# A change to a kernel

A Trainium2 kernel in Tile. Each change is traced through the code before it is run; then its result is given, and at the end why.

## The inputs

From the reference program:

~~~python
kernel_name = 'mk_sandwich_d1_jaxref_r4_2d3a0d'
~~~

The reference program's inputs, by name, type and shape:

~~~text
L0_attn_x: float32 [4, 1024, 512]
L0_attn_Wq: float32 [512, 512]
L0_attn_Wv: float32 [512, 512]
L0_attn_Wo: float32 [512, 512]
L0_attn_Wg: float32 [512, 512]
L0_attn_ln_gamma: float32 [512]
L0_attn_ln_beta: float32 [512]
L0_attn_beta: float32 [16]
L0_ffn_gate_w: float32 [512, 1536]
L0_ffn_up_w: float32 [512, 1536]
L0_ffn_down_w: float32 [1536, 512]
L0_ffn_gate_scale: float32 [1536]
L0_ffn_up_scale: float32 [1536]
L0_ffn_down_scale: float32 [512]
~~~

## The kernel

This version passes the check below. Parts that the changes do not touch are left out, as marked.

~~~python
import math
from contextlib import ExitStack
import concourse.bass as bass
import concourse.tile as tile
from concourse import mybir
from concourse.bass import ds, ts
from concourse.masks import make_identity
from concourse._compat import with_exitstack
F32 = mybir.dt.float32
I32 = mybir.dt.int32
F32R = mybir.dt.float32r
F8 = mybir.dt.float8e4
AF = mybir.ActivationFunctionType
ALU = mybir.AluOpType
P = 128
EPS = 1e-5
TINY = 2.0**-126
@with_exitstack
def retention_ffn_sandwich(
    ctx: ExitStack,
    tc: tile.TileContext,
    x: bass.AP,
# ... lines 23 to 37 left out
):
    nc = tc.nc
    NT, D = x.shape
    I = gate_w.shape[1]
    NC = D // P
    NI = I // P
    TB = 512
    NS = TB // P
    NB = NT // TB
    Q = 32
    NQ = P // Q
    const = ctx.enter_context(tc.tile_pool(name="const", bufs=1))
    wpool = ctx.enter_context(tc.tile_pool(name="weights", bufs=1))
    xpool = ctx.enter_context(tc.tile_pool(name="x", bufs=2 * NS))
    big = ctx.enter_context(tc.tile_pool(name="big", bufs=1))
    work = ctx.enter_context(tc.tile_pool(name="work", bufs=2))
    small = ctx.enter_context(tc.tile_pool(name="small", bufs=3))
    dram = ctx.enter_context(tc.tile_pool(name="dram", bufs=2 * NS, space=bass.MemoryType.DRAM))
    ps_a = ctx.enter_context(tc.tile_pool(name="ps_a", bufs=1, space=bass.MemoryType.PSUM))
    ps_f = ctx.enter_context(tc.tile_pool(name="ps_f", bufs=2, space=bass.MemoryType.PSUM))
    ps_d = ctx.enter_context(tc.tile_pool(name="ps_d", bufs=1, space=bass.MemoryType.PSUM))
    class InOrder:
        def __init__(self, engine):
            self.engine = engine
        def __getattr__(self, name):
            op = getattr(self.engine, name)
            return lambda *args, **kwargs: tc.keep_in_program_order(op(*args, **kwargs))
    pe, dve, act, pool, sp = (
        InOrder(e) for e in (nc.tensor, nc.vector, nc.scalar, nc.gpsimd, nc.sync)
    )
    def load_x(t, s, queues):
        xt = xpool.tile([P, D], F32, tag="x", name=f"x_{t}_{s}")
        w = D // len(queues)
        for h, queue in enumerate(queues):
            queue.dma_start(xt[:, ts(h, w)], x[ds(t * TB + s * P, P), ts(h, w)])
        return xt
    x_first = [load_x(0, s, [sp, act]) for s in range(NS)]
    def load_const(src, cols, name):
        t = const.tile([P, cols], F32, tag=name, name=name)
        act.dma_start(t, src)
        return t
    def load_square(src, name):
        w = wpool.tile([P, NC, D], F32, tag=name, name=name)
        v = src.rearrange("(c p) f -> p c f", p=P)
        for h in range(2):
            sp.dma_start(w[:, 2 * h : 2 * h + 2, :], v[:, 2 * h : 2 * h + 2, :])
        return w
    beta_sb = load_const(beta, NC, "beta_sb")
    wv_sb = load_square(wvT, "wv_sb")
    wq_sb = load_square(wqT, "wq_sb")
    gamma_sb = load_const(gamma, NC, "gamma_sb")
    lnb_sb = load_const(lnb, NC, "lnb_sb")
# ... lines 90 to 92 left out
    gate_sb = wpool.tile([P, NC, I], F32R, tag="gate_sb", name="gate_sb")
    up_sb = wpool.tile([P, NC, I], F32R, tag="up_sb", name="up_sb")
    down_sb = wpool.tile([P, NI, D], F32R, tag="down_sb", name="down_sb")
# ... lines 96 to 98 left out
    PW = 2 * NC * P
# ... lines 100 to 106 left out
    ident = const.tile([P, P], F32, tag="ident", name="ident")
    make_identity(nc, ident)
    mean_r = const.tile([P, P], F32R, tag="mean_r", name="mean_r")
    mean_w = mean_r.bitcast(F32)
    dve.memset(mean_w, 1.0 / D)
    eps_sb = const.tile([P, 1], F32, tag="eps_sb", name="eps_sb")
    dve.memset(eps_sb, EPS)
    neg_low = const.tile([P, 1], F32, tag="neg_low", name="neg_low")
    dve.memset(neg_low, -(2.0**-6))
    low_unit = const.tile([P, 1], F32, tag="low_unit", name="low_unit")
    dve.memset(low_unit, 1.5 * 2.0**14)
    neg_max = const.tile([P, 1], F32, tag="neg_max", name="neg_max")
    dve.memset(neg_max, -448.0)
    nhalf = const.tile([P, NS], F32, tag="nhalf", name="nhalf")
    dve.memset(nhalf, -0.5)
    carry = const.tile([P, NC], F32, tag="carry", name="carry")
    NF = 2 * NI
    over = const.tile([P, NF], F32, tag="over", name="over")
    total = const.tile([P, 1], F32, tag="total", name="total")
    lam = const.tile([P, NC], F32, tag="lam", name="lam")
    act.activation(lam[:, 0:1], eps_sb, AF.Exp)
    def decay():
        act.activation(lam, beta_sb, AF.Exp, scale=-math.log(2.0))
        dve.tensor_scalar(lam, lam, -1.0, 1.0, ALU.mult, ALU.add)
        dve.tensor_scalar(lam, lam, TINY, 1.0, ALU.max, ALU.min)
    def scratch(n):
        t = big.tile([P, 4, PW], F32, tag="x1n", name=f"scr_{n}", bufs=2)
        return [t[:, j, :] for j in range(4)]
    s0, s1 = scratch(0), scratch(1)
    s2 = work.tile([P, PW], F32, tag="xn", name="scr_2", bufs=1)
    NFIRST = 8
# ... lines 138 to 140 left out
    freed_by = [
        max((m for m in range(n) if places[n][0] in places[m]), default=None)
        for n in range(len(pieces))
    ]
    def as_dst(z, n):
        return z.rearrange("p (a b) -> p a b", a=pieces[n][0].shape[1])
    def load_piece(n):
        sp.dma_start(as_dst(parts[places[n][0]], n), pieces[n][1])
    def round_weights():
        def unit(n):
            w, c = (parts[k] for k in places[n])
            dve.tensor_scalar(c.bitcast(I32), w.bitcast(I32), 0x7F800000, None, ALU.bitwise_and)
            open_units.append((n, c))
        def finish(n):
            w, c = (parts[k] for k in places[n])
            if any(m == n for m, _ in open_units):
                units()
            dve.tensor_tensor(w, w, c, ALU.add)
            yield
            dve.tensor_tensor(pieces[n][0], as_dst(w, n), as_dst(c, n), ALU.subtract)
            for m in range(n + 1, len(pieces)):
                if freed_by[m] == n:
                    load_piece(m)
            yield
        unit(0)
        yield
        for n in range(len(pieces)):
            if n + 1 < len(pieces):
                unit(n + 1)
                yield
            yield from finish(n)
    open_units = []
    rounding = round_weights()
    def units():
        while open_units:
            _, c = open_units.pop(0)
            act.activation(c, c, AF.Relu, bias=neg_low)
            act.activation(c, c, AF.Identity, scale=1.5 * 2.0**20, bias=low_unit)
    def rounds(n, now=True):
        for _ in range(n):
            next(rounding, None)
            if now:
                units()
    def find_over():
        k = 0
        for j in range(4):
            for w in (gate_sb, up_sb, down_sb):
                v = w[:, ts(j, NI // 4), :] if w is down_sb else w[:, :, ts(j, I // 4)]
                for sign in (1.0, -1.0):
                    tag = "ret" if k >= 6 else "xn"
                    seen = work.tile(list(v.shape), F8, tag=tag, name=f"seen_{k}", bufs=2 if k >= 6 else 1)
                    act.activation(
                        seen, v.bitcast(F32), AF.Relu, bias=neg_max, scale=sign,
                        accum_out=over[:, k : k + 1], saturate=False,
                    )
                    k += 1
                    yield
    search = find_over()
    def pass_over():
        dve.reduce_sum(total, over, mybir.AxisListType.X)
        po = ps_tile("over_all")
        pe.matmul(po[:, :1], mean_w, total, start=True, stop=True)
        dve.tensor_scalar(total, po[:, :1], 3e38, 3e38, ALU.mult, ALU.mult)
        dve.tensor_scalar(total, total, 0.0, None, ALU.mult)
        dve.tensor_scalar(ds_sb, ds_sb, total, None, ALU.add)
    def stats(src, mv):
        st = small.tile([P, 6], F32, tag="st", name="st")
        dve.bn_stats(st, src)
        dve.bn_aggr(mv, st)
    def rstd_in_place(var, n):
        pool.tensor_scalar(var, var, EPS, 1.0, ALU.add, ALU.mult)
        pool.tensor_tensor(var, var, nhalf[:, :n], ALU.pow)
    def moments(src):
        mv = small.tile([P, 2], F32, tag="mv", name="mv")
        stats(src, mv)
        rstd_in_place(mv[:, 1:2], 1)
        return mv
    def center_scale(dst, src, mv):
        dve.tensor_scalar(dst, src, mv[:, 0:1], mv[:, 1:2], ALU.subtract, ALU.mult)
    def shift_scale(dst, src, mv):
        nb = small.tile([P, 1], F32, tag="nb", name="nb", bufs=1)
        act.activation(nb, mv[:, 0:1], AF.Identity, scale=-1.0)
        act.activation(nb, nb, AF.Identity, scale=mv[:, 1:2])
        act.activation(dst, src, AF.Identity, bias=nb, scale=mv[:, 1:2])
    def project(po, w, col, parts, tokens=slice(None)):
        out = po.rearrange("p (g j) -> p g j", j=Q) if len(parts[0].shape) == 4 else po
        for c in range(NC):
            for h, part in enumerate(parts):
                pe.matmul(
                    out[:, tokens], w[:, c, ts(col, P)], part[:, c, tokens],
                    start=(c == 0 and h == 0), stop=(c == NC - 1 and h == len(parts) - 1),
                )
    homes = {"pa0": ps_a, "pa1": ps_a, "pf": ps_f, "pd0": ps_d, "pd1": ps_d, "pd2": ps_d, "pd3": ps_d}
    pa_turn = [1]
    def ps_tile(name, home="pa"):
        if home == "pa":
            pa_turn[0] = 1 - pa_turn[0]
            home = f"pa{pa_turn[0]}"
        elif home[:2] == "pa":
            pa_turn[0] = int(home[2])
        return homes[home].tile([P, TB], F32, tag=home, name=name)
    def turn(src, name, home="pa"):
        pt = ps_tile(name, home).rearrange("p (c j) -> p c j", c=NC)
        for c in range(NC):
            pe.transpose(pt[:, c, :], src[:, ts(c, P)], ident)
        return pt
    def turn_by_blocks(dst, src, tag, name):
        t = work.tile([P, NQ, NC, Q], F32, tag=tag, name=name)
        dve.transpose(t, src.rearrange("p (c a i) -> p a c i", c=NC, a=NQ))
        m = dram.tile([P, NQ, NC, Q], F32, tag="turn", name=f"m{name}", bufs=2)
        for b in range(NQ):
            sp.dma_start(
                m[:, b].rearrange("(a i) c j -> i a (c j)", a=NQ),
                t[ts(b, Q)].rearrange("i a c j -> i a (c j)"),
            )
        sp.dma_start(dst, m)
    FAST = 3
    H = TB // 2
    order = [("v", j) for j in (1, 6, 2, 7, 4, 5, 3)]
    order += [("q", j) for j in (1, 6, 2, 7, 4, 5, 3)]
    order += [("g", j) for j in (1, 2, 6, 7, 4, 5, 3)]
    banks = {"v": {1: 0, 6: 1, 5: 0}, "q": {1: 1, 6: 0, 5: 1}, "g": {1: 0, 6: 0, 5: 1}}
    squares = {"v": (wvT, wv_sb), "q": (wqT, wq_sb), "g": (wgT, lambda: wg_sb)}
    operands = {}
    def weight_sums():
        for k, (src, w) in squares.items():
            w = w() if callable(w) else w
            v = src.rearrange("(c p) f -> p c f", p=P)
            a11, a12, a21, a22 = (w[:, i : i + 2, o : o + H] for o in (0, H) for i in (0, 2))
            operands[k] = {1: v[:, 0:2, 0:H], 2: v[:, 2:4, 0:H], 4: v[:, 2:4, H:D]}
            done = {}
            for j, x, y, op in (
                (5, a21, a22, ALU.add), (6, 5, a11, ALU.subtract),
                (7, a11, a21, ALU.subtract), (3, a12, 6, ALU.subtract),
            ):
                t = work.tile([P, D], F32, tag="tok", name=f"sum_{k}{j}", bufs=4)
                done[j] = t.rearrange("p (c f) -> p c f", c=2)
                x, y = (done[o] if isinstance(o, int) else o for o in (x, y))
                dve.tensor_tensor(done[j], x, y, op)
                operands[k][j] = dram.tile([P, 2, H], F32, tag=f"sum_{k}{j}", name=f"dsum_{k}{j}", bufs=1)
                sp.dma_start(operands[k][j], done[j])
                yield
    sums = weight_sums()
    RING = 4
    total_products = len(order) * (NB - FAST)
    fetched = [0]
    def fetch_weights():
        n = fetched[0]
        if n < total_products:
            k, j = order[n % len(order)]
            sp.dma_start(w_ring[:, n % RING], operands[k][j])
            fetched[0] += 1
    class Retention:
        def __init__(self, t, xt=None):
            self.t = t
            self.xt = xt or [load_x(t, s, [sp]) for s in range(NS)]
            self.mv = small.tile([P, NS, 2], F32, tag="mv4", name=f"mv4_{t}", bufs=2)
            self.pv, self.pq, self.pg, self.ret, self.g = {}, {}, {}, {}, {}
            self.po, self.mvo, self.x1n, self.ptx, self.kept = {}, {}, {}, {}, {}
            self.center = shift_scale if t < 2 else center_scale
            self.fast = t >= FAST
            self.made = 0
        def stats(self, s):
            stats(self.xt[s], self.mv[:, s, :])
        def rstd(self, s=None):
            if s is None:
                rstd_in_place(self.mv[:, :, 1], NS)
            else:
                rstd_in_place(self.mv[:, s, 1:2], 1)
        def new_xnT(self):
            self.xnT = big.tile([P, TB // Q, NC, Q], F32, tag="xnT", name=f"xnT_{self.t}")
            self.by_chunk = self.xnT.rearrange("p g c j -> p c g j")
        def shift(self):
            mean, rstd = self.mv[:, :, 0], self.mv[:, :, 1]
            pool.tensor_scalar(mean, mean, -1.0, 1.0, ALU.mult, ALU.mult)
            pool.tensor_tensor(mean, mean, rstd, ALU.mult)
        def norm_x(self, s, shifted=False):
            if self.t < 3:
                xn = work.tile([P, D], F32, tag="tok", name=f"xn_{self.t}_{s}", bufs=4)
            else:
                self.pair = work.tile([P, 2, D], F32, tag="xn", name=f"xn_{self.t}_{s}", bufs=1)
                xn = self.pair[:, 0, :]
            if shifted:
                mean, rstd = self.mv[:, s, 0:1], self.mv[:, s, 1:2]
                act.activation(xn, self.xt[s], AF.Identity, bias=mean, scale=rstd)
            else:
                center_scale(xn, self.xt[s], self.mv[:, s, :])
            self.x1n[s] = xn
        def turn_x(self, s, home="pa"):
            self.ptx[s] = turn(self.x1n.pop(s), f"ptx_{self.t}_{s}", home)
        def keep_x(self, s, copy=act.copy):
            copy(self.by_chunk[:, :, ts(s, NQ)], self.ptx.pop(s).rearrange("p c (b j) -> p c b j", j=Q))
        def send_x(self, s):
            if s == 0:
                self.m = dram.tile([TB, D], F32, tag="turn_x", name=f"mx_{self.t}", bufs=2)
            if self.t < 3:
                sq = work.tile([P, D], F32, tag="ret", name=f"xs_{self.t}_{s}")
            else:
                sq = self.pair[:, 1, :]
            dve.transpose(
                sq.rearrange("p (a c j) -> p a c j", a=NQ, c=NC),
                self.x1n.pop(s).rearrange("p (c a i) -> p a c i", c=NC, a=NQ),
            )
            sp.dma_start(self.m[ts(s, P), :], sq)
        def fetch_x(self):
            for a in range(NQ):
                sp.dma_start(
                    self.xnT[ts(a, Q)].rearrange("p g c j -> p g (c j)"),
                    self.m[:, ts(a, P)].rearrange("(g i) f -> i g f", i=Q),
                )
        def input_sums(self, *which):
            x = self.by_chunk
            b11, b12, b21, b22 = (
                x[:, i : i + 2, g : g + TB // Q // 2, :] for i in (0, 2) for g in (0, TB // Q // 2)
            )
            ts_ = [t_sums[:, k].rearrange("p c (g j) -> p c g j", j=Q) for k in range(4)]
            self.right = {1: b11, 2: b21, 3: b22, 5: ts_[0], 6: ts_[1], 7: ts_[2], 4: ts_[3]}
            ops = {1: (ts_[0], b12, b11), 2: (ts_[1], b22, ts_[0]), 3: (ts_[2], b22, b12), 4: (ts_[3], b21, ts_[1])}
            for k in which:
                dst, x, y = ops[k]
                pool.tensor_tensor(dst, x, y, ALU.subtract)
        def products(self, n=1):
            for _ in range(n):
                self.product()
        def product(self):
            k, j = order[self.made]
            n = (self.t - FAST) * len(order) + self.made
            self.made += 1
            w = w_ring[:, n % RING]
            if j in (1, 6, 5):
                bank = ps_tile(f"p{k}{j}_{self.t}", f"pa{banks[k][j]}").rearrange("p (c f) -> p c f", c=2)
                if j == 6:
                    self.bank_b = bank
                else:
                    self.bank_a = bank
            bank = self.bank_b if j in (6, 7, 4) else self.bank_a
            for o in range(2):
                out_ = bank[:, o]
                if len(self.right[j].shape) == 4:
                    out_ = out_.rearrange("p (g j) -> p g j", j=Q)
                for c in range(2):
                    pe.matmul(
                        out_, w[:, c, ts(o, P)], self.right[j][:, c],
                        start=(j in (1, 6, 5) and o == 0 and c == 0), stop=True,
                        skip_group_check=True,
                    )
            fetch_weights()
            c12, p1, s167 = (mids[:, m] for m in (1, 2, 3))
            if j == 1:
                act.copy(p1, bank)
            elif j == 6:
                dve.tensor_tensor(c12, bank, p1, ALU.add)
            elif j == 7:
                dve.tensor_tensor(s167, bank, p1, ALU.add)
            elif j == 2:
                self.take(k, 0, 0, bank)
            elif j == 4:
                dve.tensor_tensor(p1, bank, p1, ALU.add)
                self.take(k, 1, 0, p1)
            elif j == 5:
                dve.tensor_tensor(s167, bank, s167, ALU.add)
                self.take(k, 1, 1, s167)
            else:
                dve.tensor_tensor(c12, bank, c12, ALU.add)
                self.take(k, 0, 1, c12)
        def take(self, k, o, h, src):
            if k == "v":
                if o == h == 0:
                    self.y = big.tile([P, NC, TB], F32, tag="y", name=f"y_{self.t}")
                first = (self.t * TB) % seq == 0
                for c in (2 * o, 2 * o + 1):
# ... lines 412 to 415 left out
                    dve.tensor_tensor_scan(
                        self.y[:, c, ts(h, H)], lam[:, c : c + 1].to_broadcast([P, H]),
                        src[:, c - 2 * o], start, ALU.mult, ALU.add,
                    )
                if h:
                    dve.tensor_copy(carry[:, ts(o, 2)], self.y[:, ts(o, 2), TB - 1])
            elif k == "q":
                y = self.y[:, ts(o, 2), ts(h, H)]
                dve.tensor_tensor(y, src, y, ALU.mult)
                if o == h == 0:
                    self.sum = work.tile([P, TB], F32, tag="rstd", name=f"ysum_{self.t}", bufs=1)
                to = self.sum[:, ts(h, H)]
                if o == h:
                    pool.tensor_tensor(to, y[:, 0], y[:, 1], ALU.add)
                else:
                    pool.tensor_tensor(to, to, y[:, 0], ALU.add)
                    pool.tensor_tensor(to, to, y[:, 1], ALU.add)
            else:
                act.activation(mids[:, 2 * o + h], src, AF.Silu)
        def v(self, c, home="pa", tokens=slice(None)):
            if c not in self.pv:
                self.pv[c] = ps_tile(f"pv_{self.t}_{c}", home)
            project(self.pv[c], wv_sb, c, [self.by_chunk], tokens)
        def scan(self, c):
            home = big if self.t == 1 and c > 1 else work
            tag, bufs = ("fuse", 3) if home is big else ("ret", 2)
            self.ret[c] = ret = home.tile([P, TB], F32, tag=tag, name=f"ret_{self.t}_{c}", bufs=bufs)
            first = (self.t * TB) % seq == 0
            dve.tensor_tensor_scan(
                ret,
                lam[:, c : c + 1].to_broadcast([P, TB]),
                self.pv.pop(c),
                0.0 if first else carry[:, c : c + 1],
                ALU.mult,
                ALU.add,
            )
            dve.tensor_copy(carry[:, c : c + 1], ret[:, TB - 1 : TB])
        def q(self, c, home="pa", tokens=slice(None)):
            if c not in self.pq:
                self.pq[c] = ps_tile(f"pq_{self.t}_{c}", home)
            project(self.pq[c], wq_sb, c, [self.by_chunk], tokens)
        def y_of(self, c):
            if c == 0:
                self.y = big.tile([P, NC, TB], F32, tag="y", name=f"y_{self.t}")
                self.sum = work.tile([P, TB], F32, tag="rstd", name=f"ysum_{self.t}", bufs=1)
            y = self.y
            dve.tensor_tensor(y[:, c, :], self.pq.pop(c), self.ret.pop(c), ALU.mult)
            if c == 1:
                pool.tensor_tensor(self.sum, y[:, 0, :], y[:, 1, :], ALU.add)
            elif c > 1:
                pool.tensor_tensor(self.sum, self.sum, y[:, c, :], ALU.add)
        def halves(self):
            self.hi, self.lo = (
                work.tile([P, TB], F32R, tag="ret", name=f"half_{self.t}") for _ in range(2)
            )
            act.copy(self.hi, self.sum)
            dve.tensor_tensor(self.lo, self.sum, self.hi, ALU.subtract)
        def average(self, dst):
            if self.t == 0:
                pe.matmul(dst, mean_w, self.sum, start=True, stop=True)
            else:
                pe.matmul(dst, mean_r, self.hi, start=True, stop=False)
                pe.matmul(dst, mean_r, self.lo, start=False, stop=True)
        def mean(self):
            self.mu = ps_tile(f"mu_{self.t}", "pa1" if self.fast else "pa")
            self.average(self.mu)
        def center_y(self):
            y = self.y
            self.sum = work.tile([P, TB], F32, tag="rstd", name=f"sqsum_{self.t}", bufs=1)
            for c in range(NC):
                dve.tensor_tensor(y[:, c, :], y[:, c, :], self.mu, ALU.subtract)
                if c == 0:
                    act.activation(self.sum, y[:, 0, :], AF.Square)
                else:
                    sq = work.tile([P, TB], F32, tag="ret", name=f"sq_{self.t}_{c}")
                    act.activation(sq, y[:, c, :], AF.Square)
                    pool.tensor_tensor(self.sum, self.sum, sq, ALU.add)
        def var(self):
            var = ps_tile(f"var_{self.t}", "pa1" if self.fast else "pa")
            self.average(var)
            self.sum = work.tile([P, TB], F32, tag="rstd", name=f"rstd_{self.t}", bufs=1)
            act.activation(self.sum, var, AF.Sqrt, bias=eps_sb)
        def rstd_y(self):
            dve.reciprocal(self.sum, self.sum)
        def gate(self, c, home="pa"):
            self.pg[c] = ps_tile(f"pg_{self.t}_{c}", home)
            project(self.pg[c], wg_sb, c, [self.by_chunk])
        def silu(self, c):
            home = big if self.t == 0 and c == 3 else work
            tag = "fuse" if home is big else "sg"
            self.g[c] = home.tile([P, TB], F32, tag=tag, name=f"g_{self.t}_{c}", bufs=3)
            act.activation(self.g[c], self.pg.pop(c), AF.Silu)
        def g_of(self, c, home="pa"):
            self.gate(c, home)
            self.silu(c)
        def scale_y(self, c):
            y = self.y
            dve.scalar_tensor_tensor(
                y[:, c, :], y[:, c, :], gamma_sb[:, c : c + 1], self.sum, ALU.mult, ALU.mult
            )
        def gate_y(self, c):
            y = self.y[:, c, :]
            if self.fast:
                y = y.rearrange("p (h f) -> p h f", h=2)
                g = mids[:, 2 * (c // 2) : 2 * (c // 2) + 2, c % 2, :]
            else:
                g = self.g.pop(c)
            dve.scalar_tensor_tensor(y, y, lnb_sb[:, c : c + 1], g, ALU.add, ALU.mult)
        def z(self, c):
            self.scale_y(c)
            self.gate_y(c)
        def o(self, s, home="pa"):
            self.po[s] = ps_tile(f"po_{self.t}_{s}", home)
            for c in range(NC):
                pe.matmul(
                    self.po[s], self.y[:, c, ts(s, P)], wo_sb[:, c, :],
                    start=(c == 0), stop=(c == NC - 1),
                )
        def o_moments(self, s):
            self.mvo[s] = moments(self.po[s])
        def x1_of(self, s):
            self.x1n[s] = work.tile([P, D], F32, tag="tok", name=f"x1n_{self.t}_{s}", bufs=4)
            self.center(self.x1n[s], self.po.pop(s), self.mvo[s])
            pool.tensor_tensor(self.xt[s], self.xt[s], self.x1n[s], ALU.add)
            self.kept[s] = dram.tile([P, D], F32, tag="kept", name=f"kept_{self.t}_{s}")
            sp.dma_start(self.kept[s], self.xt[s])
        def x1_moments(self, s):
            self.mvo[s] = moments(self.xt[s])
        def x1n_of(self, s):
            self.center(self.x1n[s], self.xt[s], self.mvo.pop(s))
        def new_x1nT(self):
            self.x1nT = big.tile(
                [P, 2, NC, TB], F32R, tag="x1n", name=f"x1nT_{self.t}", bufs=2
            )
            self.pt = {}
        def turn_x1n(self, s, home="pa"):
            self.pt[s] = turn(self.x1n.pop(s), f"pt1_{self.t}_{s}", home)
        def move_x1n(self, s):
            x1n = self.x1n.pop(s)
            dst = x1n.rearrange("p (b c j) -> p b c j", b=NQ, c=NC)
            turn_by_blocks(dst, x1n, "ret", f"xs1_{self.t}_{s}")
            self.pt[s] = dst.rearrange("p b c j -> p c b j")
        def part(self, h, s):
            part = self.x1nT[:, h, :, ts(s, P)]
            if len(self.pt[s].shape) == 4:
                part = part.rearrange("p c (b j) -> p c b j", j=Q)
            return part
        def upper_of(self, s):
            act.copy(self.part(0, s), self.pt[s])
        def rest_of(self, s):
            dve.tensor_tensor(self.part(1, s), self.pt[s], self.part(0, s), ALU.subtract)
            self.pt.pop(s)
    class Ffn:
        def __init__(self, a):
            self.t, self.kept = a.t, a.kept
            self.parts = [a.x1nT[:, 0], a.x1nT[:, 1]]
            self.f, self.g = {}, {}
            self.last = self.t == NB - 1
            self.lag = 4 if self.last else 2
            if self.last:
                self.more = [
                    big.tile([P, 2, 2, TB], F32R, tag=tag, name=f"more_{tag}") for tag in ("xnT", "y")
                ]
        def gate(self, i):
            pg = ps_f.tile([P, TB], F32, tag="pf", name=f"pfg_{self.t}_{i}")
            project(pg, gate_sb, i, self.parts)
            self.g[i] = work.tile([P, TB], F32, tag="sg", name=f"gate_{self.t}_{i}", bufs=3)
            act.activation(self.g[i], pg, AF.Silu, scale=gs_sb[:, i : i + 1])
        def up(self, i):
            self.pu = ps_f.tile([P, TB], F32, tag="pf", name=f"pfu_{self.t}_{i}")
            project(self.pu, up_sb, i, self.parts)
        def fuse(self, i):
            g = self.g[i]
            dve.scalar_tensor_tensor(g, self.pu, us_sb[:, i : i + 1], g, ALU.mult, ALU.mult)
            k = i % 7
            if self.last and k > 2:
                f = self.more[(k - 3) // 2][:, (k - 3) % 2, :, :]
            else:
                f = big.tile([P, 2, TB], F32R, tag="fuse", name=f"fuse_{self.t}_{i}", bufs=3)
            act.copy(f[:, 0, :], g)
            self.f[i] = f
        def rest(self, i):
            f = self.f[i]
            dve.tensor_tensor(f[:, 1, :], self.g.pop(i), f[:, 0, :], ALU.subtract)
        def sums(self):
            self.pds = [ps_tile(f"pd_{self.t}_{s}", f"pd{s}") for s in range(NS)]
        def down(self, i, tokens=None):
            f = self.f[i]
            for s in range(NS) if tokens is None else tokens:
                for h in range(2):
                    pe.matmul(
                        self.pds[s], f[:, h, ts(s, P)], down_sb[:, i, :],
                        start=(i == 0 and h == 0), stop=(i == NI - 1 and h == 1),
                    )
        def fetch(self):
            self.x1 = []
            for s in range(NS):
                x1 = xpool.tile([P, D], F32, tag="x", name=f"x1_{self.t}_{s}")
                sp.dma_start(x1, self.kept[s])
                self.x1.append(x1)
            self.d = [None] * NS
            self.mv = small.tile([P, NS, 2], F32, tag="mv4", name=f"mvd_{self.t}", bufs=2)
        def scale(self, s):
            self.d[s] = work.tile([P, D], F32, tag="tok", name=f"d_{self.t}_{s}", bufs=4)
            dve.tensor_tensor(self.d[s], self.pds[s], ds_sb, ALU.mult)
        def stats(self, s):
            stats(self.d[s], self.mv[:, s, :])
        def rstd(self, s=None):
            if s is None:
                rstd_in_place(self.mv[:, :, 1], NS)
            else:
                rstd_in_place(self.mv[:, s, 1:2], 1)
        def shift(self):
            mean, rstd = self.mv[:, :, 0], self.mv[:, :, 1]
            pool.tensor_scalar(mean, mean, -1.0, 1.0, ALU.mult, ALU.mult)
            pool.tensor_tensor(mean, mean, rstd, ALU.mult)
        def norm_shifted(self, s):
            mean, rstd = self.mv[:, s, 0:1], self.mv[:, s, 1:2]
            act.activation(self.d[s], self.d[s], AF.Identity, bias=mean, scale=rstd)
        def rstd_by_root(self, s):
            var = self.mv[:, s, 1:2]
            act.activation(var, var, AF.Sqrt, bias=eps_sb)
            dve.reciprocal(var, var)
        def norm(self, s, center=center_scale):
            center(self.d[s], self.d[s], self.mv[:, s, :])
        def add(self, s, engine=pool):
            if engine is dve and s == NS - 1:
                return self.add_halves(s)
            engine.tensor_tensor(self.d[s], self.d[s], self.x1[s], ALU.add)
            if self.t == 0:
                late[s] = dram.tile([P, D], F32, tag="late", name=f"late_{s}", bufs=NS)
                sp.dma_start(late[s], self.d[s])
            else:
                self.store(s)
        def add_halves(self, s):
            for h, queue in enumerate((sp, act)):
                cols = ts(h, D // 2)
                dve.tensor_tensor(self.d[s][:, cols], self.d[s][:, cols], self.x1[s][:, cols], ALU.add)
                queue.dma_start(out[ds(self.t * TB + s * P, P), cols], self.d[s][:, cols])
        def store(self, s):
            sp.dma_start(out[ds(self.t * TB + s * P, P), :], self.d[s])
    late = {}
    def fetch_late():
        for s in range(NS):
            d = work.tile([P, D], F32, tag="tok", name=f"late_{s}", bufs=4)
            sp.dma_start(d, late[s])
            late[s] = d
    def store_late():
        for s in range(NS):
            act.activation(late[s], late[s], AF.Identity, bias=total)
            sp.dma_start(out[ds(s * P, P), :], late[s])
    def warm(n):
        for _ in range(n):
            pe.matmul(idle, mean_w, mean_w, start=True, stop=True)
    idle = ps_d.tile([P, P], F32, tag="pd0", name="idle")
    for n in range(4):
        load_piece(n)
    wg_sb = load_square(wgT, "wg_sb")
    a = Retention(0, x_first)
    a.new_xnT()
    warm(14)
    early, later = slice(0, TB // Q // 2), slice(TB // Q // 2, TB // Q)
    a.stats(0)
    a.rstd(0)
    for s in range(NS):
        if s + 1 < NS:
            a.stats(s + 1)
            a.rstd(s + 1)
        a.norm_x(s)
        a.turn_x(s)
        a.keep_x(s)
# ... lines 687 to 696 left out
    a.v(0, "pf", later)
    a.scan(0)
    rounds(2)
    a.v(1, "pf", later)
    a.scan(1)
    a.q(0)
    a.y_of(0)
    rounds(2)
    a.q(1)
    a.y_of(1)
    rounds(2)
    a.v(2, "pf")
    a.scan(2)
    rounds(2)
    a.q(2)
    a.y_of(2)
    rounds(2)
    a.v(3, "pf")
    a.scan(3)
    rounds(1)
    b.stats(0)
    a.q(3)
    a.y_of(3)
    for s in range(1, NS):
        b.stats(s)
    b.rstd()
    b.shift()
    a.g_of(0, "pf")
    a.mean()
    a.center_y()
    a.g_of(1, "pf")
    for s in range(NS):
        b.norm_x(s, True)
    rounds(6, now=False)
    a.gate(2, "pf")
    b.new_xnT()
# ... lines 733 to 748 left out
    b.v(1, "pf")
    b.scan(0)
    b.v(2)
    b.scan(1)
    rounds(3)
    b.v(3, "pf")
    b.scan(2)
    rounds(1)
    b.scan(3)
    a.o(0, "pd0")
    a.o_moments(0)
    rounds(1)
    a.x1_of(0)
    a.o(1, "pd1")
# ... lines 763 to 789 left out
    a.rest_of(1)
    b.y_of(0)
    a.rest_of(2)
    rounds(3, now=False)
    a.turn_x1n(3)
    a.upper_of(3)
    b.q(2, "pd0", early)
    units()
    a.rest_of(3)
    b.y_of(1)
    look = [2, 2, 2, 0, 1, 3, 3, 3, 2, 2, 2, 2]
    l = None
    for t in range(NB):
        f, n = Ffn(a), None
        fast = b is not None and b.fast
        for i in range(NI):
            if t > 0 and (t > 1 or i):
                (f if i else l).rest((i - 1) % NI)
            if t == 0 and i == 0:
                n = Retention(2)
                rounds(3, now=False)
            if l and i == 0:
                l.fetch()
            if l and i == 2:
                for s in range(NS if b else NS // 2):
                    l.scale(s)
            if l and not b and i == 3:
                for s in range(NS // 2, NS):
                    l.scale(s)
            if l and b and not fast and i == 3:
                l.norm(0)
                l.add(0)
                l.norm(1)
                l.add(1)
            if l and not b and i in (6, 7):
                for s in range(2 * i - 12, 2 * i - 10):
                    l.norm(s)
                    l.add(s)
            if fast and i == 3:
                l.stats(3)
                l.rstd()
                l.shift()
            if n and i == 6 and t > 0:
                n.stats(2)
                n.stats(3)
                n.rstd()
                if n.fast:
                    n.shift()
            if b and not fast and i == 5:
                b.z(0)
            if b and i >= 8:
                b.x1_moments(i - 8)
            f.gate(i)
            if t == 0 and i in (5, 6):
                n.norm_x(2 * i - 10, True)
                n.norm_x(2 * i - 9, True)
            for _ in range(look[i] // 2 if t == 1 else 0):
                next(search)
            if fast and i in (0, 1, 2, 3, 4, 5, 6):
                b.product()
            if fast and i == 2:
                l.stats(0)
            if fast and i == 4:
                l.norm_shifted(2)
                l.norm_shifted(3)
            if fast and i == 6:
                b.gate_y(2)
                b.gate_y(3)
            if b and t == 0 and i < 2:
                b.q(i + 2, tokens=slice(None) if i else later)
                b.y_of(i + 2)
            if b and not fast and t > 0 and i < 3:
                b.v(i + 1)
                b.scan(i + 1)
            if l and b and not fast and i == 2:
                l.stats(0)
                l.stats(1)
            if b and not fast and i == 3:
                b.halves()
                units()
                if t == 0:
                    rounds(3, now=False)
                b.g_of(0)
                b.mean()
                b.center_y()
                if t == 0:
                    n.stats(3)
                    n.rstd()
                    n.shift()
            if b and not fast and i == 4:
                b.halves()
                if t == 0:
                    rounds(3, now=False)
                b.g_of(1)
                b.var()
            if b and not fast and i == 5:
                b.g_of(2)
                b.z(1)
            if b and not fast and i == 6:
                b.g_of(3)
                b.z(2)
                if t == 0:
                    b.z(3)
            if b and 7 <= i <= 10:
                b.o(i - 7)
            if b and i == 8:
                b.new_x1nT()
            if b and i >= 8:
                b.x1n_of(i - 8)
            if b and 8 <= i < 11:
                b.move_x1n(i - 8)
            if b and i >= 9:
                b.upper_of(i - 9)
            if b and 7 <= i <= 10:
                b.o_moments(i - 7)
            if n and n.fast and i == 11:
                n.input_sums(1, 2)
            units()
            f.up(i)
            f.fuse(i)
            if b and not fast and i == 4:
                b.rstd_y()
            if n and i == 11:
                if n.fast:
                    n.products(2)
                else:
                    n.v(0)
                    n.scan(0)
                b.turn_x1n(3, "pf")
                b.upper_of(3)
            if fast and i < 6:
                b.product()
            if fast and i == 2:
                l.stats(1)
            if fast and i == 3:
                b.halves()
                l.norm_shifted(0)
                l.norm_shifted(1)
                l.add(0)
# ... lines 929 to 939 left out
            if t == 0:
                if i < 8 and i != 3:
                    rounds(3, now=False)
                f.rest(i)
                if i < 3:
                    n.stats(i)
            for _ in range((look[i] + 1) // 2 if t == 1 else 0):
                next(search)
            if l and b and not fast and i == 2:
                l.stats(2)
                l.stats(3)
                l.rstd()
            if l and not b and i in (4, 5):
                l.stats(2 * i - 8)
                l.stats(2 * i - 7)
                if i == 5:
                    l.rstd()
            if l and b and not fast and i == 3:
                l.norm(2)
                l.add(2)
                l.norm(3)
                l.add(3)
            if b and not fast and t > 0 and i < 3:
                b.q(i + 1)
                b.y_of(i + 1)
            if b and not fast and i == 6 and t > 0:
                b.z(3)
            if n and i == 5 and t == 1:
                n.stats(0)
                n.stats(1)
            if n and i == 6:
                n.new_xnT()
            if b and 7 <= i <= 10:
                b.x1_of(i - 7)
            if b and i >= 9:
                b.rest_of(i - 9)
            if n and t > 0 and 6 <= i <= 9:
                n.norm_x(i - 6, n.fast)
                n.send_x(i - 6)
            if t == 0 and i in (5, 6):
                n.send_x(2 * i - 10)
                n.send_x(2 * i - 9)
            if n and i == (9 if t else 7):
                n.fetch_x()
            if b and n and i == 11:
                b.rest_of(3)
            if n and i == 11:
                if n.fast:
                    n.product()
                    n.input_sums(3, 4)
                else:
                    n.q(0)
                    n.y_of(0)
            if i == f.lag:
                f.sums()
            if f.lag <= i < (NI if b else NI - 1):
                f.down(i - f.lag)
            elif l and i < 2 and (b or i == 0):
                l.down(NI - 2 + i if b else NI - 1)
            if b and not n and i == 11:
                b.turn_x1n(3)
                b.upper_of(3)
                b.rest_of(3)
                f.down(NI - 2)
            if fast and i < 3:
                b.product()
            if fast and i == 2:
                l.stats(2)
            if fast and i == 3:
                b.mean()
                b.center_y()
            if fast and i == 4:
                b.product()
                b.var()
                b.rstd_y()
            if n and n.fast and i == 11:
                n.product()
            if n and t > 1 and i == 5:
                n.stats(0)
                n.stats(1)
            if t == 1 and i < 2:
                for _ in range(6):
                    next(sums, None)
            if t == 1 and i == 6:
                t_sums = wpool.tile([P, 4, 2, H], F32, tag="wv_sb", name="t_sums")
                w_ring = wpool.tile([P, RING, 2, H], F32, tag="wq_sb", name="w_ring")
                mids = wpool.tile([P, 4, 2, H], F32, tag="wg_sb", name="mids")
                for _ in range(RING):
                    fetch_weights()
            if b and i == 4 and 0 < t < NB - 2:
                n = Retention(t + 2)
            if t == 2 and i == 1:
                pass_over()
            if t == 2 and i == 4:
                fetch_late()
            if t == 2 and i == 5:
                store_late()
        l, a, b = f, b, n
    l.fetch()
# ... lines 1039 to 1050 left out
    for s in range(NS):
        l.scale(s)
        l.stats(s)
        l.rstd_by_root(s)
        if s < NS - 1:
            l.norm(s, shift_scale)
    for s in range(NS - 1):
        l.add(s, dve)
    l.norm(3)
    l.add(3, dve)
def kernel(**inputs):
# ... lines 1062 to 1064 left out
    def given(name):
        return _np.asarray(inputs[name])
    def by_partition(a):
        return a.reshape(-1, P).T
    x = given("L0_attn_x")
    B, L, D = x.shape
    beta = given("L0_attn_beta")
    laid = {
        "x": x.reshape(B * L, D),
        "wqT": given("L0_attn_Wq").T,
        "wvT": given("L0_attn_Wv").T,
        "woT": given("L0_attn_Wo").T,
        "wgT": given("L0_attn_Wg").T,
        "gamma": by_partition(given("L0_attn_ln_gamma")),
        "lnb": by_partition(given("L0_attn_ln_beta")),
# ... lines 1080 to 1086 left out
    }
    nc = _bacc.Bacc("TRN2", target_bir_lowering=False, num_devices=1)
    arrays, args = {}, []
    for name, a in laid.items():
        a = _np.ascontiguousarray(a)
        arrays[f"in_{name}"] = a
        args.append(nc.dram_tensor(f"in_{name}", a.shape, mybir.dt.from_np(a.dtype), kind="ExternalInput").ap())
    out = nc.dram_tensor("out_0", (B * L, D), F32, kind="ExternalOutput").ap()
    with tile.TileContext(nc) as tc:
        retention_ffn_sandwich(tc, *args, out, L)
    r = _run(nc, [arrays], core_ids=[0])
    return r.results[0]["out_0"].reshape(B, L, D)
~~~

## The check

Each version is built for the chip and then run in the instruction-level simulator with its race detector on. The run must end, and the outputs must be finite and agree with the reference within bounds. A version can fail by a data race, a semaphore race, a deadlock, NaN or inf, wrong values, a read of memory that it has not written, or a refusal by the build. The simulator fills memory that was never written with NaN and refuses most reads of bytes that still belong to an earlier tile. Tile gives a tile its slot at its first write; tiles of one tag take their slots in the order in which the code first writes them, while other ready work may be reordered; a deadlock over slots is found when the kernel is built.

## Change 1, to the kernel above

~~~diff
--- before.py
+++ after.py
@@ -198,11 +198,15 @@
     search = find_over()
     def pass_over():
         dve.reduce_sum(total, over, mybir.AxisListType.X)
+        yield
         po = ps_tile("over_all")
         pe.matmul(po[:, :1], mean_w, total, start=True, stop=True)
+        yield
         dve.tensor_scalar(total, po[:, :1], 3e38, 3e38, ALU.mult, ALU.mult)
         dve.tensor_scalar(total, total, 0.0, None, ALU.mult)
         dve.tensor_scalar(ds_sb, ds_sb, total, None, ALU.add)
+        yield
+    passing = pass_over()
     def stats(src, mv):
         st = small.tile([P, 6], F32, tag="st", name="st")
         dve.bn_stats(st, src)
@@ -254,33 +258,33 @@
                 t[ts(b, Q)].rearrange("i a c j -> i a (c j)"),
             )
         sp.dma_start(dst, m)
-    FAST = 3
+    FAST = 2
     H = TB // 2
     order = [("v", j) for j in (1, 6, 2, 7, 4, 5, 3)]
     order += [("q", j) for j in (1, 6, 2, 7, 4, 5, 3)]
     order += [("g", j) for j in (1, 2, 6, 7, 4, 5, 3)]
     banks = {"v": {1: 0, 6: 1, 5: 0}, "q": {1: 1, 6: 0, 5: 1}, "g": {1: 0, 6: 0, 5: 1}}
-    squares = {"v": (wvT, wv_sb), "q": (wqT, wq_sb), "g": (wgT, lambda: wg_sb)}
+    squares = {"v": (wvT, wv_sb), "q": (wqT, wq_sb)}
     operands = {}
-    def weight_sums():
-        for k, (src, w) in squares.items():
-            w = w() if callable(w) else w
-            v = src.rearrange("(c p) f -> p c f", p=P)
-            a11, a12, a21, a22 = (w[:, i : i + 2, o : o + H] for o in (0, H) for i in (0, 2))
-            operands[k] = {1: v[:, 0:2, 0:H], 2: v[:, 2:4, 0:H], 4: v[:, 2:4, H:D]}
-            done = {}
-            for j, x, y, op in (
-                (5, a21, a22, ALU.add), (6, 5, a11, ALU.subtract),
-                (7, a11, a21, ALU.subtract), (3, a12, 6, ALU.subtract),
-            ):
-                t = work.tile([P, D], F32, tag="tok", name=f"sum_{k}{j}", bufs=4)
-                done[j] = t.rearrange("p (c f) -> p c f", c=2)
-                x, y = (done[o] if isinstance(o, int) else o for o in (x, y))
-                dve.tensor_tensor(done[j], x, y, op)
-                operands[k][j] = dram.tile([P, 2, H], F32, tag=f"sum_{k}{j}", name=f"dsum_{k}{j}", bufs=1)
-                sp.dma_start(operands[k][j], done[j])
-                yield
-    sums = weight_sums()
+    def weight_sums(k):
+        src, w = squares[k]
+        v = src.rearrange("(c p) f -> p c f", p=P)
+        a11, a12, a21, a22 = (w[:, i : i + 2, o : o + H] for o in (0, H) for i in (0, 2))
+        operands[k] = {1: v[:, 0:2, 0:H], 2: v[:, 2:4, 0:H], 4: v[:, 2:4, H:D]}
+        done = {}
+        for j, x, y, op in (
+            (5, a21, a22, ALU.add), (6, 5, a11, ALU.subtract),
+            (7, a11, a21, ALU.subtract), (3, a12, 6, ALU.subtract),
+        ):
+            t = work.tile([P, D], F32, tag="tok", name=f"sum_{k}{j}", bufs=4)
+            done[j] = t.rearrange("p (c f) -> p c f", c=2)
+            x, y = (done[o] if isinstance(o, int) else o for o in (x, y))
+            pool.tensor_tensor(done[j], x, y, op)
+        return done
+    def keep_sums(k, done):
+        for j, t in done.items():
+            operands[k][j] = dram.tile([P, 2, H], F32, tag=f"sum_{k}{j}", name=f"dsum_{k}{j}", bufs=1)
+            sp.dma_start(operands[k][j], t)
     RING = 4
     total_products = len(order) * (NB - FAST)
     fetched = [0]
@@ -671,6 +675,7 @@
     for n in range(4):
         load_piece(n)
     wg_sb = load_square(wgT, "wg_sb")
+    squares["g"] = wgT, wg_sb
     a = Retention(0, x_first)
     a.new_xnT()
     warm(14)
@@ -816,11 +821,6 @@
             if l and not b and i == 3:
                 for s in range(NS // 2, NS):
                     l.scale(s)
-            if l and b and not fast and i == 3:
-                l.norm(0)
-                l.add(0)
-                l.norm(1)
-                l.add(1)
             if l and not b and i in (6, 7):
                 for s in range(2 * i - 12, 2 * i - 10):
                     l.norm(s)
@@ -833,8 +833,7 @@
                 n.stats(2)
                 n.stats(3)
                 n.rstd()
-                if n.fast:
-                    n.shift()
+                n.shift()
             if b and not fast and i == 5:
                 b.z(0)
             if b and i >= 8:
@@ -847,6 +846,8 @@
                 next(search)
             if fast and i in (0, 1, 2, 3, 4, 5, 6):
                 b.product()
+            if t == 2 and i == 1:
+                next(passing)
             if fast and i == 2:
                 l.stats(0)
             if fast and i == 4:
@@ -858,28 +859,22 @@
             if b and t == 0 and i < 2:
                 b.q(i + 2, tokens=slice(None) if i else later)
                 b.y_of(i + 2)
-            if b and not fast and t > 0 and i < 3:
-                b.v(i + 1)
-                b.scan(i + 1)
-            if l and b and not fast and i == 2:
-                l.stats(0)
-                l.stats(1)
+            if t == 0 and i < 3:
+                k = "vqg"[i]
+                done = weight_sums(k)
             if b and not fast and i == 3:
                 b.halves()
                 units()
-                if t == 0:
-                    rounds(3, now=False)
+                rounds(3, now=False)
                 b.g_of(0)
                 b.mean()
                 b.center_y()
-                if t == 0:
-                    n.stats(3)
-                    n.rstd()
-                    n.shift()
+                n.stats(3)
+                n.rstd()
+                n.shift()
             if b and not fast and i == 4:
                 b.halves()
-                if t == 0:
-                    rounds(3, now=False)
+                rounds(3, now=False)
                 b.g_of(1)
                 b.var()
             if b and not fast and i == 5:
@@ -888,8 +883,7 @@
             if b and not fast and i == 6:
                 b.g_of(3)
                 b.z(2)
-                if t == 0:
-                    b.z(3)
+                b.z(3)
             if b and 7 <= i <= 10:
                 b.o(i - 7)
             if b and i == 8:
@@ -902,21 +896,19 @@
                 b.upper_of(i - 9)
             if b and 7 <= i <= 10:
                 b.o_moments(i - 7)
-            if n and n.fast and i == 11:
-                n.input_sums(1, 2)
+            if n and i == 11:
+                n.input_sums(2)
             units()
             f.up(i)
             f.fuse(i)
-            if b and not fast and i == 4:
+            if t == 0 and i == 4:
                 b.rstd_y()
             if n and i == 11:
-                if n.fast:
-                    n.products(2)
-                else:
-                    n.v(0)
-                    n.scan(0)
+                n.products(2)
                 b.turn_x1n(3, "pf")
                 b.upper_of(3)
+            if t == 2 and i == 1:
+                next(passing)
             if fast and i < 6:
                 b.product()
             if fast and i == 2:
@@ -945,28 +937,11 @@
                     n.stats(i)
             for _ in range((look[i] + 1) // 2 if t == 1 else 0):
                 next(search)
-            if l and b and not fast and i == 2:
-                l.stats(2)
-                l.stats(3)
-                l.rstd()
             if l and not b and i in (4, 5):
                 l.stats(2 * i - 8)
                 l.stats(2 * i - 7)
                 if i == 5:
                     l.rstd()
-            if l and b and not fast and i == 3:
-                l.norm(2)
-                l.add(2)
-                l.norm(3)
-                l.add(3)
-            if b and not fast and t > 0 and i < 3:
-                b.q(i + 1)
-                b.y_of(i + 1)
-            if b and not fast and i == 6 and t > 0:
-                b.z(3)
-            if n and i == 5 and t == 1:
-                n.stats(0)
-                n.stats(1)
             if n and i == 6:
                 n.new_xnT()
             if b and 7 <= i <= 10:
@@ -974,7 +949,7 @@
             if b and i >= 9:
                 b.rest_of(i - 9)
             if n and t > 0 and 6 <= i <= 9:
-                n.norm_x(i - 6, n.fast)
+                n.norm_x(i - 6, True)
                 n.send_x(i - 6)
             if t == 0 and i in (5, 6):
                 n.send_x(2 * i - 10)
@@ -984,12 +959,8 @@
             if b and n and i == 11:
                 b.rest_of(3)
             if n and i == 11:
-                if n.fast:
-                    n.product()
-                    n.input_sums(3, 4)
-                else:
-                    n.q(0)
-                    n.y_of(0)
+                n.product()
+                n.input_sums(3, 4)
             if i == f.lag:
                 f.sums()
             if f.lag <= i < (NI if b else NI - 1):
@@ -1012,15 +983,16 @@
                 b.product()
                 b.var()
                 b.rstd_y()
-            if n and n.fast and i == 11:
+            if n and i == 10:
+                n.input_sums(1)
+            if n and i == 11:
                 n.product()
-            if n and t > 1 and i == 5:
+            if t == 0 and i < 3:
+                keep_sums(k, done)
+            if n and t > 0 and i == 5:
                 n.stats(0)
                 n.stats(1)
-            if t == 1 and i < 2:
-                for _ in range(6):
-                    next(sums, None)
-            if t == 1 and i == 6:
+            if t == 0 and i == 7:
                 t_sums = wpool.tile([P, 4, 2, H], F32, tag="wv_sb", name="t_sums")
                 w_ring = wpool.tile([P, RING, 2, H], F32, tag="wq_sb", name="w_ring")
                 mids = wpool.tile([P, 4, 2, H], F32, tag="wg_sb", name="mids")
@@ -1028,8 +1000,8 @@
                     fetch_weights()
             if b and i == 4 and 0 < t < NB - 2:
                 n = Retention(t + 2)
-            if t == 2 and i == 1:
-                pass_over()
+            if t == 2 and i == 0:
+                next(passing)
             if t == 2 and i == 4:
                 fetch_late()
             if t == 2 and i == 5:
~~~

### Trace

1. Hunks in order.
- `pass_over` becomes the generator `passing`: reduce into `total`; "pa" tile `over_all` plus matmul; three DVE ops on `total` and `ds_sb`.
- `FAST = 2`. `weight_sums(k)` moves to Pool, with four "tok" tiles (bufs=4). `keep_sums` stores them to DRAM tags `sum_{k}{j}`.
- `squares["g"]` is set after `wg_sb` is loaded.
- The non-fast branches for t>0 go; `n.shift()`, `norm_x(.., True)` and the products become unconditional.
- `next(passing)` runs at t=2: end of i=0, then twice in i=1.
- `weight_sums` and `keep_sums` run at t=0, i<3.
- `input_sums(1)` moves to i=10, `input_sums(2)` stays at i=11.
- `t_sums`, `w_ring` and `mids` (tags wv_sb, wq_sb, wg_sb, bufs=1) are made at t=0, i=7.

2. Roles. At t=0, b=Retention(1) is not fast and n=Retention(2) is now fast. At t=1, b=Retention(2), `fast` is true, l=Ffn(0). Every later b is fast, so the removed `l and b and not fast` blocks have no trip left. Their work falls to the fast branches: `l.stats(0..2)` at i=2, `l.stats(3)`, `rstd`, `shift` at i=3, `norm_shifted` at i=3 and 4. Lines 929 to 939 are left out and hold the rest of that path. `n.shift()` under `t > 0` meets n=Retention(t+2), always fast, and `norm_x(i - 6, True)` reads the shifted mean it produces.

3. Do the "tok" slots suffice for the sums at t=0, i=0..2? `done` holds four live tiles, equal to bufs=4. Sum 6 reads sum 5, sum 3 reads sum 6, all inside the set. Earlier "tok" holders are a's `x1n`, consumed by `a.turn_x1n(3)` before the loop, and a's and b's `xn`, turned before `b.v(1, "pf")`. No l exists at t=0. The next writers are the next k's sums, then `n.norm_x` at i=5; both follow `keep_sums` at the end of the trip, whose DMAs release the slots. Pool operands are `wv_sb`, `wq_sb`, `wg_sb` and "tok" tiles, all F32 SBUF, so none lies in PSUM, which is closed to GpSimd. No cycle forms here.

4. Are the weight tiles finished before their slots are retaken? `wv_sb`: `b.v(3, "pf")` is before the loop, `weight_sums("v")` at i=0. `wq_sb`: `b.q(i + 2)` at i<2, sums at i=1. `wg_sb`: sums at i=2, `b.g_of(3)` at i=6. First writes of the successors: `w_ring` at i=7, `t_sums` at i=10, `mids` at i=11 (`act.copy(p1, bank)`). `n.v(0)` and `n.q(0)` are removed, and operands 1, 2, 4 come from DRAM. All readers precede the new writes.

5. `fetch_weights` at t=0, i=7 fetches v1, v6, v2, v7; `operands["v"][6]` and `[7]` were stored at i=0. `total_products = 21*(NB-2)` and the ring index `(self.t - FAST) * len(order) + self.made` starts at 0 for Retention(2), matching `fetched`.

6. Is `input_sums(1)` at i=10 safe? It reads `xnT`, filled by `fetch_x` at i=9 (i=7 for t=0). It writes `ts_[0]`, read last by b's g5. At i=11 `input_sums(2)` reads `ts_[0]` and writes `ts_[1]` before v6. `self.right` is rebuilt on each call from n's `by_chunk`. Count of b's products: 4 made at i=11 of the previous block (v1, v6, v2, v7); i=0, 1, 2 give three each (v4 v5 v3; q1 q6 q2; q7 q4 q5); i=3 two (q3 g1); i=4 three (g2 g6 g7); i=5 two (g4 g5); i=6 one (g3). Total 4+9+2+3+2+1=21, ended by i=6, well ahead of i=10.

7. Where do the stages of `passing` land among the banks at t=2? Banks for v: 1 on pa0, 6 on pa1, 5 on pa0; for q: 1 on pa1, 6 on pa0, 5 on pa1.
- i=0: v4 (pa1), v5 (new pa0, `pa_turn` 0), v3 (pa0, read by `dve.tensor_tensor(c12, bank, c12)`). End of i=0: call 1, `reduce_sum`.
- i=1: first product q1 takes pa1, sets `pa_turn[0] = 1`, becomes `bank_a`. Call 2: `ps_tile("over_all")` flips `pa_turn` to 0 and takes pa0, whose v5/v3 tile has no reader left. Matmul written.
- After `f.fuse`: call 3, `dve.tensor_scalar(total, po[:, :1], ...)` reads po. It stands directly before `if fast and i < 6: b.product()`, which is q6 on pa0.
The reader of po is thus ahead of q6's allocation on DVE and waits only on the earlier matmul. q2 later accumulates on pa1, which po never touched, so the `start=True` of the po matmul clears no bits of an open group. `f.up` uses "pf". `fast` must hold at t=2, which needs b; `pass_over` already sat in that trip in the passing code with FAST=3 and `total_products` positive, so Retention(3) exists. The slot chain closes.

8. Is `over` complete at the earlier read? `look` sums to 2+2+2+0+1+3+3+3+2+2+2+2=24, equal to `NF = 2 * NI` = 24 and to 4*3*2 yields. All run at t=1, so the reduce at t=2, i=0 reads 24 written columns. Three calls meet three yields, with no StopIteration. `ds_sb` is updated at i=1, before `l.scale` at i=2, and `store_late` reads `total` at i=5, as before.

9. t=1 now runs the fast path together with `search`. `seen` takes tag "xn" (bufs=1) for k<6, at i=0..2, and "ret" (bufs=2) afterwards. Retention(3)'s `pair` uses "xn" from i=6; the "xn" tiles are long finished. For "ret": `look[3]=0`; `halves` at i=3 takes both slots and `b.mean()` reads them at the end of i=3, then `center_y` rotates `sq`. At i=4, `look[4] // 2` is 0 and `(1+1)//2` is 1, so one `seen` (k=6) is written after lines 929 to 939 and before the printed `b.var()`.

10. That placement raises a question: `b.var()` reads `self.hi`, `self.lo`, so a second `halves` is needed between `center_y` at i=3 and `var` at the end of i=4. No printed fast branch holds it, and lines 929 to 939 are left out. The printed lines do fix the order if it lies there or earlier in i=4: hi, lo, then `seen_6`, then `var`. `seen_6` needs hi's slot, released by the matmul in `average`. On ACT, `seen_6` precedes what that PE step needs? PE order at the end of i=4: `f.up`, product g6, `f.down(2)`, product g7, then var on "pa1". `homes["pa1"]`: g6 is on pa0, g1 on pa0, mu on pa1 already read by `center_y`. g6 needs pa0 freed by g2's `take` Silu on ACT, traced early in i=4, before `seen_6`. g6 and g7 readers are DVE. `f.down(2)` needs `f[2]`, made earlier, and `pds` released by `l.scale` at i=2. The var matmul needs hi (ACT, before `seen_6`) and lo (DVE). So PE reaches var without any ACT work behind `seen_6`; the Sqrt follows `seen_6` once hi is released. DVE between: g6 and g7 sums need only PE and `p1`, which ACT copied for g1 at i=3, before `seen_6`. Slow, but acyclic.

11. i=5 and 6 at t=1: `seen` tiles have no reader beyond their own instruction, and `move_x1n` from i=8 is unchanged. Retention(2)'s scan start lies in the left-out part of `take`; `carry` is written by `b.scan(3)` of Retention(1) for all four columns beforehand.

12. Weighing. No certain fault appears. The riskiest new accesses are `over_all` on pa0, closed by the third `next(passing)` standing before q6, and `seen_6` behind the halves, closed by `var` needing no later ACT work. A slot deadlock through unseen lines remains the main residual risk. The version should pass.

Verdict before the run: it passes the check (chance of passing: 72 in 100).

### Result

The version passed the check. It also gave the right result on a Trainium2 chip.

## Why change 1 passed

A near version deadlocked:

~~~text
DeadlockException: Deadlock detected!
Tile pq6_3_2428 (needed by I-2429, InstMatmult from kernel.py::64) is waiting for a slot of tag 'pa0' of pool 'ps_a' (bufs=1); all of that tag's slots are held by over_all_2414.
If the tiles on a line above must be live at the same time, raise bufs= for their tag or give some of them another tag.
  line 1067, in kernel: with tile.TileContext(nc) as tc:
~~~

From that version to this one:

~~~diff
--- before.py
+++ after.py
@@ -908,8 +908,8 @@
                 b.turn_x1n(3, "pf")
                 b.upper_of(3)
+            if t == 2 and i == 1:
+                next(passing)
             if fast and i < 6:
                 b.product()
-            if t == 2 and i == 1:
-                next(passing)
             if fast and i == 2:
                 l.stats(1)
@@ -990,5 +990,5 @@
             if t == 0 and i < 3:
                 keep_sums(k, done)
-            if n and t > 1 and i == 5:
+            if n and t > 0 and i == 5:
                 n.stats(0)
                 n.stats(1)
~~~

The tightest place is the PSUM tag "pa0" in `ps_a`, which has `bufs=1`. At t=2, i=1 product q1 takes pa1 and sets `pa_turn[0]` to 1, so `ps_tile("over_all")` in the second `next(passing)` flips to pa0. The only reader of `po` is `dve.tensor_scalar(total, po[:, :1], ...)`, traced by the third call. That call stands before `if fast and i < 6: b.product()`, which is q6 with `banks["q"][6]` equal to 0. The slot is therefore released by an instruction that waits only on its own matmul and on earlier DVE work.

The near version traced the third call after that product. Its message names the pair: `pq6_3_2428` waits for pa0, held by `over_all_2414`. There `dve.tensor_tensor(c12, bank, p1, ALU.add)` of q6 came first, and `InOrder` keeps DVE in program order. The reader of `po` waited behind that add, the add waited for the q6 matmul, and the matmul waited for the slot. Tile found the cycle while building, so no program existed. The second hunk only adds `n.stats(0)` and `n.stats(1)` at t=1 and touches no "pa0" tile.

The rule comes from the code and the message: a one-slot tag is released only after its readers, so on an engine kept in program order these must precede any instruction of that engine that needs the next tile. Before the change `pass_over()` ran whole, so no product stood between write and read.

The trace in hindsight. The forecast was right. Step 7 decided it: `over_all` lands on pa0 and the third `next(passing)` precedes q6. Step 10 is right in "g6 needs pa0 freed by g2's `take` Silu": `banks["g"]` puts product 1 on pa0 and products 6 and 5 on pa0 and pa1 as {1: 0, 6: 0, 5: 1}, so that statement holds; the counts of 21 products and 24 columns also hold. Step 11 is false in crediting `b.scan(3)` with all four columns of `carry`: `scan(c)` writes only column c, and the four calls `b.scan(0)` to `b.scan(3)` fill it together, so its conclusion stands. Steps 2, 10 and 11 rested on left-out lines: the remaining fast path, a second `halves`, and the scan start in `take`. Step 7 inferred that Retention(3) exists; the name `pq6_3_2428` confirms it. The pass settles the doubt about `seen_6` and the "ret" slots.

To carry over. When a helper that holds a `bufs=1` PSUM tile is split into stages and interleaved with other work on engines kept in program order, find the next tile of that tag and check that the held tile's last reader is traced before any same-engine instruction that depends on that next tile.
